# Four-layer conditioned network alternating attention with Mamba selective scans

A Trainium2 kernel in raw Bass, and a series of changes to it. Each change is traced through the code, then its result is given.

The kernel runs four layers over four blocks of 512 tokens, with attention in layers 0 and 2 and a Mamba scan in two directions in layers 1 and 3. In the scan, ACT and DVE scale the inputs of each state into `UT`, PE transposes them into PSUM, DVE scans them into `HB`, and Pool multiplies `HB` by a row of C held in `CB`. Tiles from `PAIRED` upward go through `PR` straight to a PE accumulation; lower tiles are added over two states in `PR2` by DVE before PE sums them. The sync engine reloads the two slots of `CB`, each holding two states, through `spread_c`. Counting semaphores order the steps; those in `scan_sems` start from `CREDIT`.

## The inputs

The reference program's inputs, by name, type and shape:

~~~text
x: float32 [32, 64, 256]
cond_1024: float32 [32, 256]
mask_BxS_bf0: bool [32, 64]
L0_cond_w_adaln1: float32 [512, 256]
L0_cond_b_adaln1: float32 [512]
L0_cond_w_adaln2: float32 [512, 256]
L0_cond_b_adaln2: float32 [512]
L0_cond_wq: float32 [256, 256]
L0_cond_bq: float32 [256]
L0_cond_wk: float32 [256, 256]
L0_cond_bk: float32 [256]
L0_cond_wv: float32 [256, 256]
L0_cond_bv: float32 [256]
L0_cond_wo: float32 [256, 256]
L0_cond_bo: float32 [256]
L0_cond_w1: float32 [1024, 256]
L0_cond_b1: float32 [1024]
L0_cond_w2: float32 [256, 1024]
L0_cond_b2: float32 [256]
L1_cond_norm1_w: float32 [256]
L1_cond_norm1_b: float32 [256]
L1_cond_norm2_w: float32 [256]
L1_cond_norm2_b: float32 [256]
L1_cond_adaln1_W: float32 [256, 768]
L1_cond_adaln1_b: float32 [768]
L1_cond_adaln2_W: float32 [256, 768]
L1_cond_adaln2_b: float32 [768]
L1_cond_in_proj_W: float32 [256, 1024]
L1_cond_conv_w: float32 [512, 1, 4]
L1_cond_conv_b: float32 [512]
L1_cond_x_proj_W: float32 [512, 80]
L1_cond_dt_proj_W: float32 [16, 512]
L1_cond_dt_proj_b: float32 [512]
L1_cond_A_log: float32 [512, 32]
L1_cond_Dp: float32 [512]
L1_cond_out_proj_W: float32 [512, 256]
L1_cond_w1: float32 [256, 384]
L1_cond_w2: float32 [256, 384]
L1_cond_w3: float32 [384, 256]
L2_cond_Wqkv: float32 [256, 768]
L2_cond_Wproj: float32 [256, 256]
L2_cond_bproj: float32 [256]
L2_cond_W1: float32 [256, 1024]
L2_cond_b1: float32 [1024]
L2_cond_W2: float32 [1024, 256]
L2_cond_b2: float32 [256]
L2_cond_g1: float32 [256]
L2_cond_be1: float32 [256]
L2_cond_g2: float32 [256]
L2_cond_be2: float32 [256]
L2_cond_Wada: float32 [256, 1536]
L2_cond_bada: float32 [1536]
L3_cond_adaln_mamba_w: float32 [256, 768]
L3_cond_adaln_mamba_b: float32 [768]
L3_cond_adaln_mlp_w: float32 [256, 768]
L3_cond_adaln_mlp_b: float32 [768]
L3_cond_mlp_w1: float32 [256, 512]
L3_cond_mlp_w2: float32 [256, 512]
L3_cond_mlp_w3: float32 [512, 256]
L3_cond_fwd_in_w: float32 [256, 1024]
L3_cond_fwd_xproj_w: float32 [512, 640]
L3_cond_fwd_dt_bias: float32 [512]
L3_cond_fwd_A_log: float32 [512, 64]
L3_cond_fwd_D: float32 [512]
L3_cond_fwd_out_w: float32 [512, 256]
L3_cond_bwd_in_w: float32 [256, 1024]
L3_cond_bwd_xproj_w: float32 [512, 640]
L3_cond_bwd_dt_bias: float32 [512]
L3_cond_bwd_A_log: float32 [512, 64]
L3_cond_bwd_D: float32 [512]
L3_cond_bwd_out_w: float32 [512, 256]
~~~

## The kernel

This version passes the check below. Parts that the changes do not touch are left out, as marked.

~~~python
from contextlib import ExitStack
import numpy as np
import concourse.bass as bass
from concourse import mybir
P = 128
D = 256
KC = D // P
BATCH, SEQ = 32, 64
TOKENS = BATCH * SEQ
T = 512
NBLK = TOKENS // T
BB = T // SEQ
PAIRS = BB // 2
TT = T // P
HEADS, HD = 16, 16
HPC = P // HD
MLP = 1024
DI = 512
DC = DI // P
UN = 4
PAIRED = 1
SINGLE = DC - PAIRED
Y_ORDER = [*range(PAIRED, DC), *range(PAIRED)]
ACT_TILES = 2
BASE = 8
CREDIT = 16
EPS = 1e-5
VECTORS = [
    ("L0_cond_b_adaln1", 4), ("L0_cond_b_adaln2", 4), ("L0_cond_bq", 2), ("L0_cond_bk", 2),
    ("L0_cond_bv", 2), ("L0_cond_bo", 2), ("L0_cond_b1", 8), ("L0_cond_b2", 2),
    ("L1_cond_norm1_w", 2), ("L1_cond_norm1_b", 2), ("L1_cond_norm2_w", 2), ("L1_cond_norm2_b", 2),
    ("L1_cond_adaln1_b", 6), ("L1_cond_adaln2_b", 6), ("L1_cond_conv_b", 4),
    ("L1_cond_dt_proj_b", 4), ("L1_cond_Dp", 4),
# ... lines 34 to 42 left out
VCONV = _at
NVEC = _at + 16
SITES = [
# ... lines 46 to 58 left out
SCALE, SHIFT, GATE = range(3)
ATTN = {
# ... lines 61 to 64 left out
MAMBA = {
# ... lines 66 to 68 left out
class Steps:
    def __init__(self, semaphore, names):
        self.semaphore, self.names, self.next = semaphore, names, 0
        self.place = {n: i + 1 for i, n in enumerate(names)}
        assert len(self.place) == len(names)
    def sem(self, name):
        assert self.names[self.next] == name, (self.names[self.next], name)
        self.next += 1
        return self.semaphore
    def count(self, block, name):
        return block * len(self.names) + (BASE + self.place[name])
    def previous(self, block, name):
        ahead = len(self.names) - self.place[name]
        assert ahead < BASE
        return block * len(self.names) + (BASE - ahead)
    def lead(self, name):
        return self.place[name]
    def before(self, block):
        return block * len(self.names) + BASE
def norm_steps(name):
    return [[f"{name}_mean", f"{name}_var"], [f"{name}_square", f"{name}_rstd"], [f"{name}_centred", f"{name}_h"]]
ACT_NORMS = ["next_square", "next_rstd", "ln2_square", "ln2_rstd"]
DVE_NORMS = ["ln2_centred", "next_h", "ln2_h"]
# ... lines 92 to 107 left out
def mamba_steps(cfg):
    pe, act, dve = [], [], []
    for d in range(2):
# ... lines 111 to 124 left out
        dve += [f"y{d}_{j}" for j in Y_ORDER]
        if d == 0 and not cfg["conv"]:
            pe += [f"in1_{j}" for j in range(DC)]
        if d == 1:
            pe += ["next_mean"]
            dve += ["next_centred"]
        if d == 1 or not cfg["conv"]:
            pe += [f"out{d}_{j}" for j in range(KC)]
            dve += [f"x{d}_{j}" for j in range(KC)]
    pe += ["next_var", "ln2_mean", "ln2_var"]
    act += ACT_NORMS
    dve += DVE_NORMS
    for j in range(cfg["hidden"]):
        pe += [f"gate{j}", f"up{j}"]
        act += [f"silu{j}"]
        dve += [f"glu{j}"]
    pe += ["down0", "down1"]
    dve += ["end0", "end1"]
    return pe, act, dve, []
def build(nc, a, out, c_rows):
    f32, bf16, u8 = mybir.dt.float32, mybir.dt.bfloat16, mybir.dt.uint8
    ALU, ACT, AX = mybir.AluOpType, mybir.ActivationFunctionType, mybir.AxisListType
    ds = bass.ds
    ctx = ExitStack()
    with ctx:
        def sb(name, shape, dt=f32):
            return ctx.enter_context(nc.sbuf_tensor(name, shape, dt))
        def sem(name):
            return ctx.enter_context(nc.semaphore(name))
        X = sb("x_stream", [P, KC, TOKENS])
        MOD = sb("modulation", [P, len(SITES), 3, KC, BATCH])
        VEC = sb("vectors", [P, NVEC])
        ZERO = sb("zero_col", [P, 1])
        EPSC = sb("eps_col", [P, 1])
        ONEC = sb("one_col", [P, 1])
        COND = sb("cond", [P, KC, BATCH])
        CSILU = sb("cond_silu", [P, KC, BATCH])
        IDENT = sb("ident", [P, P])
        MEAN = sb("mean_weights", [P, P])
        HMASK = sb("head_mask", [P, HPC])
        CAUSAL = sb("causal_add", [P, SEQ])
        KEYADD = sb("key_mask_add", [P, BATCH // 2, SEQ])
        KEYU8 = sb("key_mask", [P, BATCH // 2, SEQ], u8)
        ZROW = sb("zero_block", [P, T], bf16)
        IDB = sb("ident_bf", [P, P], bf16)
        A1 = sb("decay1", [P, DC, 32])
        A3 = sb("decay3", [P, 2, DC, 64])
        WA = sb("weights_a", [P, 6144])
        WC = sb("weights_c", [P, 15360])
        WORK = sb("work", [P, 21504])
        PS = ctx.enter_context(nc.psum_tensor("psum", [P, 8, T], f32))
        def region(base, at, *dims):
            n = int(np.prod(dims))
            v = base[:, at:at + n]
            if len(dims) == 1:
                return v
            names = "abcd"[:len(dims)]
            return v.rearrange(f"p ({' '.join(names)}) -> p {' '.join(names)}",
                               **{k: s for k, s in zip(names[1:], dims[1:])})
        H = H1 = sb("normed1", [P, KC, T])
        H2 = region(WORK, 0, KC, T)
        Q = region(WORK, 1024, KC, T)
        KF = region(WORK, 2048, KC, T)
        KBD = region(WORK, 3072, 2, KC, 2, HPC * SEQ)
        VBD = WORK[:, 7168:9216].rearrange("p (b h r d) -> p b h r d", b=BB, h=HEADS // 2, r=2)
        S = region(WORK, 14336, PAIRS, HEADS, SEQ)
        PT = region(WORK, 11264, 2, HEADS // 2, P)
        AO = region(WORK, 13312, KC, T)
        G = region(WORK, 14336, MLP // P, T)
        XC_A = region(WORK, 18432, KC, T)
        SQ_A = region(WORK, 19456, KC, T)
        RSTD_A = region(WORK, 20480, T)
        LN_A = (XC_A, SQ_A, RSTD_A)
        NEXT_A = (region(WORK, 3072, KC, T), region(WORK, 4096, KC, T), region(WORK, 5120, T))
        TMP_A = region(WORK, 20992, T)
        Z = region(WORK, 1024, DC, T)
        XS = region(WORK, 3072, DC, T)
        DT = region(WORK, 5120, DC, T)
        DTXT = region(WORK, 7168, TT, DI)
        UT = region(WORK, 9216, 2, TT, DI)
        DA = region(WORK, 13312, DC, T)
        HB = region(WORK, 15360, DC, T)
        PR = region(WORK, 17408, DC, T)
        BT = region(WORK, 19456, TT, 64)
        CROW = WORK[0:64, 19712:20224]
        CB = {1: region(WC, 11776, 2, 2, T), 3: region(WA, 512, 2, 2, T)}
        XC_M, SQ_M = region(WORK, 9216, KC, T), region(WORK, 10240, KC, T)
        RSTD_M, TMP_M = region(WORK, 11264, T), region(WORK, 11776, T)
        LN_M = (XC_M, SQ_M, RSTD_M)
        NEXT_M = (region(WORK, 7168, KC, T), region(WORK, 8192, KC, T), region(WORK, 12288, T))
        PR2 = {1: region(WC, 11264, PAIRED, T), 3: region(WA, 0, PAIRED, T)}
        SOFT = PR
        SG = region(WORK, 13312, 4, T)
        GLU = region(WORK, 15360, 4, T)
        XPRE = region(WC, 6656, DC, T)
        YS = region(WC, 8704, DC, T)
        DTR = region(WC, 10752, T)
# ... lines 222 to 224 left out
        WQKVO = region(WA, 0, KC, 4 * D)
        W1A, W2A = region(WA, 2048, KC, MLP), region(WA, 4096, MLP // P, D)
        W1 = dict(inp=region(WC, 0, KC, 2 * DI), rank=region(WC, 2048, DC, 16), B=region(WC, 2112, DC, 32),
                  C=region(WC, 2240, DC, 32),
                  dt=region(WC, 2624, 1, 512), out=region(WC, 3136, DC, D))
        WM1 = dict(w1=region(WC, 4160, KC, 384), w2=region(WC, 4928, KC, 384), w3=region(WC, 5696, 3, D))
        W3 = [dict(inp=region(WC, o, KC, 2 * DI), dt=region(WC, o + 2048, DC, DI), B=region(WC, o + 4096, DC, 64),
                   C=region(WC, o + 4352, DC, 64),
                   out=region(WC, o + 5120, DC, D)) for o in (0, 6144)]
        WM3 = dict(w1=region(WC, 12288, KC, 512), w2=region(WC, 13312, KC, 512), w3=region(WC, 14336, 4, D))
        ADA, at = {}, 0
        for s in SITES:
# ... lines 237 to 240 left out
        NADA = len(ADA)
        def vec(name, c):
            return ZERO[:, 0:1] if name is None else VEC[:, VCOL[name] + c:VCOL[name] + c + 1]
        dma_small, dma_ada, dma_x, dma_out = sem("dma_small"), sem("dma_ada"), sem("dma_x"), sem("dma_out")
        dma_w = [sem(f"dma_weights{l}") for l in range(4)]
# ... lines 246 to 255 left out
        for l in range(4):
            lists = attention_steps() if l in ATTN else mamba_steps(MAMBA[l])
            steps.append({e: Steps(sem(f"{e}_steps{l}"), n)
                          for e, n in zip(("pe", "act", "dve", "pool"), lists)})
        crow_out = {l: sem(f"crow_out{l}") for l in MAMBA}
        c_loaded = {l: [sem(f"c_loaded{l}_slot{s}") for s in range(2)] for l in MAMBA}
        scan_sems = {l: {n: sem(f"{n}{l}") for n in (
            "scaled_act",
            "scaled_dve",
            "input_ready",
            "decay_ready",
            "state_ready",
            "prod_ready",
            "sum_done",
            "pair_added",
            "pair_summed",
        )} for l in MAMBA}
        NSMALL = 9
        block = ctx.enter_context(nc.Block())
        @block.sync
        def _(sp):
            def load(dst, src, s):
                sp.dma_start(dst, src).then_inc(s, 16)
            kp = "(k p) n -> p k n"
            load(COND[:, :, :], a["cond_t"].rearrange(kp, p=P), dma_small)
# ... lines 281 to 297 left out
            load(W2A, a["L0_cond_w2"].rearrange(kp, p=P), dma_w[0])
            sp.wait_ge(rank_zeroed, 1)
            xp = a["L1_cond_x_proj_W"].rearrange(kp, p=P)
            load(W1["inp"], a["L1_cond_in_proj_W"].rearrange(kp, p=P), dma_w[1])
# ... lines 302 to 306 left out
            for n in ("w1", "w2", "w3"):
                load(WM1[n], a[f"L1_cond_{n}"].rearrange(kp, p=P), dma_w[1])
            sp.wait_ge(steps[0]["dve"].semaphore, steps[0]["dve"].before(NBLK))
            load(WQKVO[:, :, 0:3 * D], a["L2_cond_Wqkv"].rearrange(kp, p=P), dma_w[2])
            load(WQKVO[:, :, 3 * D:4 * D], a["L2_cond_Wproj"].rearrange(kp, p=P), dma_w[2])
            load(W1A, a["L2_cond_W1"].rearrange(kp, p=P), dma_w[2])
            load(W2A, a["L2_cond_W2"].rearrange(kp, p=P), dma_w[2])
            def spread_c(l, b, d):
                N, ss = MAMBA[l]["states"], scan_sems[l]
                r = b * 2 + d
                sp.wait_ge(steps[l]["dve"].semaphore, steps[l]["dve"].count(b, f"C{d}"))
                sp.dma_start(c_rows[d, 0:N, :], CROW[0:N, :]).then_inc(crow_out[l], 16)
                with sp.Fori(0, N // UN) as i:
                    sp.wait_ge(crow_out[l], r * 16 + 16)
                    for s in range(2):
                        sp.wait_ge(ss["prod_ready"], (r * N + i * UN + 2 * s - 2) * DC + CREDIT)
                        sp.dma_start(CB[l][:, s, :, :],
                                     c_rows[d, ds(i * UN + 2 * s, 2), :].unsqueeze(0).broadcast_to([P, 2, T])
                                     ).then_inc(c_loaded[l][s], 16)
            with sp.Fori(0, NBLK) as b:
                for d in range(2):
                    spread_c(1, b, d)
            sp.wait_ge(steps[1]["dve"].semaphore, steps[1]["dve"].before(NBLK))
            for w, pre in zip(W3, ("fwd_", "bwd_")):
                xp = a[f"L3_cond_{pre}xproj_w"].rearrange(kp, p=P)
                load(w["inp"], a[f"L3_cond_{pre}in_w"].rearrange(kp, p=P), dma_w[3])
# ... lines 333 to 336 left out
            for n in ("w1", "w2", "w3"):
                load(WM3[n], a[f"L3_cond_mlp_{n}"].rearrange(kp, p=P), dma_w[3])
            with sp.Fori(0, NBLK) as b:
                for d in range(2):
                    spread_c(3, b, d)
                sp.wait_ge(steps[3]["dve"].semaphore, steps[3]["dve"].count(b, "end1"))
                sp.dma_start(out.rearrange(kp, p=P)[:, :, ds(b * T, T)], X[:, :, ds(b * T, T)]).then_inc(dma_out, 16)
            sp.wait_ge(dma_out, 16 * NBLK)
        NW = [6, 9, 4, 2 * 5 + 3]
        @block.tensor
        def _(pe):
# ... lines 348 to 364 left out
            for l in range(4):
                st = steps[l]
                mine = st["pe"]
                pe.sem_inc(mine.semaphore, BASE)
                if l in MAMBA:
                    for n in ("input_ready", "sum_done", "pair_summed"):
# ... lines 371 to 376 left out
                def average(bank, moving, done):
                    for k in range(KC):
                        last = nc.tensor.matmul(PS[:, bank, :], MEAN[:, :], moving[k],
                                                start=(k == 0), stop=(k == KC - 1))
                    last.then_inc(done, 1)
                LN, NEXT = (LN_A, NEXT_A) if l in ATTN else (LN_M, NEXT_M)
# ... lines 383 to 386 left out
                with pe.Fori(0, NBLK) as b:
                    def after(engine, name):
                        pe.wait_ge(st[engine].semaphore, st[engine].count(b, name))
                    pe.wait_ge(st["dve"].semaphore, st["dve"].previous(b, "next_h"))
                    def next_mean(bank):
                        nxt = ((b + 1) % NBLK) * T
                        average(bank, [X[:, k, ds(nxt, T)] for k in range(KC)], mine.sem("next_mean"))
                    def norms(bank, next_bank, ready):
                        after("act", "next_square")
                        average(next_bank + 1, [NEXT[1][:, k, :] for k in range(KC)], mine.sem("next_var"))
                        after("dve", ready)
                        average(bank, [X[:, k, ds(b * T, T)] for k in range(KC)], mine.sem("ln2_mean"))
                        after("act", "ln2_square")
                        average(bank + 1, [LN[1][:, k, :] for k in range(KC)], mine.sem("ln2_var"))
                    def linear(name, psum, weights, moving, chunks):
                        for k in range(chunks):
                            last = nc.tensor.matmul(psum, weights[k], moving[k],
                                                    start=(k == 0), stop=(k == chunks - 1))
                        last.then_inc(mine.sem(name), 1)
# ... lines 406 to 426 left out
                        def score(p):
                            after("pool", f"kbd{p}")
                            if p >= 2:
                                after("dve", f"sub{p - 2}")
                            for c in range(KC):
                                for r in range(2):
                                    o = (2 * p + r) * SEQ
                                    last = nc.tensor.matmul(
                                        PS[64 * r:64 * r + 64, 2 * (p % 2) + c, :], Q[:, c, o:o + SEQ],
                                        KBD[:, p % 2, c, r, :], start=True, stop=True)
                            last.then_inc(mine.sem(f"score{p}"), 1)
# ... lines 438 to 489 left out
                    N = cfg["states"]
                    hs = [H1[:, k, :] for k in range(KC)]
                    h2 = [H2[:, k, :] for k in range(KC)]
                    def project_in(d, chunks):
                        for j in chunks:
                            linear(f"in{d}_{j}", PS[:, (4 + j) % 8, :],
                                   [(W1 if l == 1 else W3[d])["inp"][:, k, j * P:(j + 1) * P] for k in range(KC)],
                                   hs, KC)
                    for d in range(2):
# ... lines 499 to 532 left out
                        for j in range(DC):
                            if j % 2 == 0:
                                after("dve", f"dtx{d}_{j // 2}")
                            for t in range(TT):
                                last = nc.tensor.transpose(PS[:, 4 + t, j * P:(j + 1) * P],
                                                           HB[:, j, t * P:(t + 1) * P], IDENT[:, :])
                        last.then_inc(mine.sem(f"dtx{d}"), 1)
                        runc = (b * 2 + d) * (N * DC) + CREDIT
                        run_act = (b * 2 + d) * (N * ACT_TILES) + CREDIT
                        run_dve = (b * 2 + d) * (N * (TT - ACT_TILES)) + CREDIT
                        run_pair = (b * 2 + d) * (N // 2 * PAIRED) + CREDIT
                        after("act", f"dtx{d}")
                        after("dve", f"dtxt{d}")
                        for j in range(DC):
                            nc.tensor.matmul(PS[:, j, :], IDB[:, :], ZROW[:, :], start=True, stop=False)
                        def transpose_input(n, j, parity):
                            if j == 0:
                                pe.wait_ge(ss["scaled_act"], run_act + (n + 1) * ACT_TILES)
                                pe.wait_ge(ss["scaled_dve"], run_dve + (n + 1) * (TT - ACT_TILES))
                            pe.wait_ge(ss["state_ready"], runc + n * DC + (j + 1 - DC))
                            for t in range(TT):
                                last = nc.tensor.transpose(PS[:, 4 + j, t * P:(t + 1) * P],
                                                           UT[:, parity, t, j * P:(j + 1) * P], IDENT[:, :])
                            last.then_inc(ss["input_ready"], 1)
                        def add_up(n, j, final):
                            pe.wait_ge(ss["prod_ready"], runc + n * DC + (j + 1))
                            nc.tensor.matmul(PS[:, j, :], IDENT[:, :], PR[:, j, :], start=False,
                                             stop=final).then_inc(ss["sum_done"], 1)
                        def add_up_pair(pair, j, final):
                            pe.wait_ge(ss["pair_added"], run_pair + pair * PAIRED + (j + 1))
                            nc.tensor.matmul(PS[:, j, :], IDENT[:, :], PR2[l][:, j, :], start=False,
                                             stop=final).then_inc(ss["pair_summed"], 1)
                        for j in range(DC):
                            transpose_input(0, j, 0)
                        def states(i, final):
                            for k in range(UN):
                                n = i * UN + k
                                more = not (final and k == UN - 1)
                                for j in range(DC):
                                    if more:
                                        transpose_input(n + 1, j, (k + 1) % 2)
                                    if j >= PAIRED:
                                        add_up(n, j, not more)
                                if k % 2:
                                    for j in range(PAIRED):
                                        add_up_pair(i * (UN // 2) + k // 2, j, not more)
                        with pe.Fori(0, N // UN - 1) as i:
                            states(i, False)
                        states(N // UN - 1, True)
                        pe.wait_ge(ss["state_ready"], runc + N * DC)
                        if d == 1:
                            next_mean(6)
                        elif not cfg["conv"]:
                            project_in(1, range(DC))
                        if d == 1 or not cfg["conv"]:
                            last = [None] * KC
                            for k in Y_ORDER:
                                after("dve", f"y{d}_{k}")
                                for c in range(KC):
                                    last[c] = nc.tensor.matmul(PS[:, 2 + 2 * d + c, :], w["out"][:, k, c * P:(c + 1) * P],
                                                               HB[:, k, :], start=(k == Y_ORDER[0]),
                                                               stop=(k == Y_ORDER[-1]))
                            for c in range(KC):
                                last[c].then_inc(mine.sem(f"out{d}_{c}"), 1)
                    m = WM1 if l == 1 else WM3
                    norms(0, 6, "x1_1")
                    after("dve", "ln2_h")
# ... lines 600 to 611 left out
        def _(act):
            f = nc.scalar.activation
            EXP_LN, GELU, SILU = 6, 10, 18
            def tables(which):
                act.add_instruction(mybir.InstLoadActFuncSet(
                    name=nc.get_next_instruction_name(), engine=act.engine, act_func_set_id=which, ins=[], outs=[]))
# ... lines 618 to 624 left out
            for l in range(4):
                st = steps[l]
                mine = st["act"]
                act.sem_inc(mine.semaphore, BASE)
                if l in MAMBA:
                    ss = scan_sems[l]
                    for n in ("scaled_act", "decay_ready"):
                        act.sem_inc(ss[n], CREDIT)
                def square(xc, sq, done):
                    f(sq, xc, ACT.Square).then_inc(done, 1)
                def rsqrt(bank, rstd, done):
                    f(rstd, PS[:, bank, :], ACT.Ln, bias=EPSC[:, 0:1])
                    act.drain()
                    f(rstd, rstd, ACT.Exp, scale=-0.5).then_inc(done, 1)
                LN, NEXT = (LN_A, NEXT_A) if l in ATTN else (LN_M, NEXT_M)
# ... lines 640 to 647 left out
                with act.Fori(0, NBLK) as b:
                    def after(engine, name):
                        act.wait_ge(st[engine].semaphore, st[engine].count(b, name))
                    def norms(bank, next_bank):
                        after("dve", "next_centred")
                        square(NEXT[0], NEXT[1], mine.sem("next_square"))
                        after("pe", "next_var")
                        rsqrt(next_bank + 1, NEXT[2], mine.sem("next_rstd"))
                        after("dve", "ln2_centred")
                        square(LN[0], LN[1], mine.sem("ln2_square"))
                        after("pe", "ln2_var")
                        rsqrt(bank + 1, LN[2], mine.sem("ln2_rstd"))
# ... lines 660 to 675 left out
                        def exps(p):
                            after("dve", f"sub{p}")
                            f(S[:, p, :, :], S[:, p, :, :], ACT.Exp).then_inc(mine.sem(f"exp{p}"), 1)
# ... lines 679 to 700 left out
                    N = cfg["states"]
                    for d in range(2):
# ... lines 703 to 745 left out
                        with act.Fori(0, N // UN) as i:
                            for k in range(UN):
                                n = i * UN + k
                                act.wait_ge(ss["input_ready"], runc + n * DC - DC)
                                for t in range(ACT_TILES):
                                    f(UT[:, k % 2, t, :], DTXT[:, t, :], ACT.Copy,
                                      scale=BT[:, t, ds(n, 1)]).then_inc(ss["scaled_act"], 1)
                                for j in range(DC):
                                    act.wait_ge(ss["state_ready"], runc + n * DC + (j + 1 - DC))
                                    seqs = DA[:, j, :].rearrange("p (b s) -> p b s", s=SEQ)
                                    dts = DT[:, j, :].rearrange("p (b s) -> p b s", s=SEQ)
# ... lines 757 to 764 left out
        def _(dve):
# ... lines 766 to 772 left out
            v.tensor_copy(IDB[:, :], IDENT[:, :])
            v.tensor_scalar(KEYADD[:, :, :], KEYU8[:, :, :], -3e38, 10.0, ALU.mult, ALU.mult).then_inc(const_ready, 1)
            dve.wait_ge(decay_exp, 1)
            v.tensor_scalar(A1[:, :, :], A1[:, :, :], -1.0, None, ALU.mult)
# ... lines 777 to 779 left out
            for i, s in enumerate(SITES):
                for kind, first in enumerate((s["scale"], s["shift"], s["gate"])):
                    if first is not None:
                        o = (i * 3 + kind) * KC * BATCH
                        c = VCOL[s["b"]] + first
# ... lines 785 to 791 left out
            for i, s in enumerate(SITES):
                if s["norm"]:
                    wcol, bcol = (VEC[:, VCOL[n]:VCOL[n] + KC].unsqueeze(2).broadcast_to([P, KC, BATCH])
                                  for n in s["norm"])
                    v.tensor_tensor(TMP_A[:, 0:KC * BATCH].rearrange("p (c n) -> p c n", c=KC),
                                    MOD[:, i, SCALE, :, :], bcol, ALU.mult)
                    dve.drain()
                    v.tensor_tensor(MOD[:, i, SHIFT, :, :], MOD[:, i, SHIFT, :, :],
                                    TMP_A[:, 0:KC * BATCH].rearrange("p (c n) -> p c n", c=KC), ALU.add)
                    v.tensor_tensor(MOD[:, i, SCALE, :, :], MOD[:, i, SCALE, :, :], wcol, ALU.mult)
                    dve.drain()
            v.tensor_copy(ZERO[:, :], ZERO[:, :]).then_inc(mods_ready, 1)
            for l in range(4):
                st = steps[l]
                mine = st["dve"]
                if l in MAMBA:
                    for n in ("scaled_dve", "state_ready", "pair_added"):
                        dve.sem_inc(scan_sems[l][n], CREDIT)
                if l == 0:
                    dve.wait_ge(dma_x, 16 * NBLK)
                def seqs(ap):
                    return ap.rearrange("p (b s) -> p b s", s=SEQ)
                def modulation(site, kind, c, b):
                    return MOD[:, site, kind, c, ds(b * BB, BB)].unsqueeze(2).broadcast_to([P, BB, SEQ])
                def centre(bank, xc, b, done):
                    for c in range(KC):
                        last = v.tensor_tensor(xc[:, c, :], X[:, c, ds(b * T, T)], PS[:, bank, :], ALU.subtract)
                    last.then_inc(done, 1)
                def scale_norm(site, xc, h, b):
                    for c in range(KC):
                        v.tensor_tensor(seqs(h[:, c, :]), seqs(xc[:, c, :]), modulation(site, SCALE, c, b), ALU.mult)
                def modulate(site, rstd, h, b, done):
                    for c in range(KC):
                        v.tensor_tensor(h[:, c, :], h[:, c, :], rstd, ALU.mult)
                    dve.drain()
                    for c in range(KC):
                        last = v.tensor_tensor(seqs(h[:, c, :]), seqs(h[:, c, :]), modulation(site, SHIFT, c, b),
                                               ALU.add)
                    last.then_inc(done, 1)
                LN, NEXT = (LN_A, NEXT_A) if l in ATTN else (LN_M, NEXT_M)
# ... lines 832 to 840 left out
                dve.drain()
                dve.sem_inc(mine.semaphore, BASE)
                with dve.Fori(0, NBLK) as b:
                    def after(engine, name):
                        dve.wait_ge(st[engine].semaphore, st[engine].count(b, name))
                    def xblk(c):
                        return X[:, c, ds(b * T, T)]
                    def mod(site, kind, c):
                        return modulation(site, kind, c, b)
                    nxt = (b + 1) % NBLK
                    def next_centre(bank):
                        after("pe", "next_mean")
                        centre(bank, NEXT[0], nxt, mine.sem("next_centred"))
                        dve.drain()
                        scale_norm(2 * l, NEXT[0], H1, nxt)
                    def norms(bank):
                        after("pe", "ln2_mean")
                        centre(bank, LN[0], b, mine.sem("ln2_centred"))
                        dve.drain()
                        scale_norm(2 * l + 1, LN[0], H2, b)
                        after("act", "next_rstd")
                        modulate(2 * l, NEXT[2], H1, nxt, mine.sem("next_h"))
                        after("act", "ln2_rstd")
                        modulate(2 * l + 1, LN[2], H2, b, mine.sem("ln2_h"))
                    def residual(name, c, bank, bias, site, tmp):
                        if site is None:
                            v.scalar_tensor_tensor(out=xblk(c), in0=PS[:, bank, :], scalar=bias, in1=xblk(c),
                                                   op0=ALU.add, op1=ALU.add).then_inc(mine.sem(name), 1)
                            return
                        v.scalar_tensor_tensor(out=seqs(tmp), in0=seqs(PS[:, bank, :]), scalar=bias,
                                               in1=mod(site, GATE, c), op0=ALU.add, op1=ALU.mult)
                        dve.drain()
                        v.tensor_tensor(xblk(c), xblk(c), tmp, ALU.add).then_inc(mine.sem(name), 1)
                        dve.drain()
                    if l in ATTN:
# ... lines 876 to 890 left out
                        def normalise(p):
                            s = S[:, p, :, :]
                            after("act", f"exp{p}")
                            v.reduce_sum(sm[:, :], s, AX.X)
                            dve.drain()
                            v.reciprocal(mx2[:, :], sm[:, :])
                            dve.drain()
                            v.tensor_tensor(s, s, mx2[:, :].unsqueeze(2).broadcast_to([P, HEADS, SEQ]),
                                            ALU.mult).then_inc(mine.sem(f"norm{p}"), 1)
                            dve.drain()
                        dve.drain()
# ... lines 902 to 917 left out
                    N = cfg["states"]
                    for d in range(2):
# ... lines 920 to 951 left out
                        for h in range(2):
# ... lines 953 to 955 left out
                            dve.drain()
                            v.tensor_tensor(HB[:, two, :], DT[:, two, :], XS[:, two, :],
                                            ALU.mult).then_inc(mine.sem(f"dtx{d}_{h}"), 1)
                        first = 0 if d == 0 else SEQ - 1
                        v.memset(DA.rearrange("p j (b s) -> p (j b) s", s=SEQ)[:, :, first:first + 1], 0.0)
                        dve.drain()
                        after("pe", f"dtx{d}")
                        for t in range(ACT_TILES, TT):
                            last = v.tensor_copy(DTXT[:, t, :], PS[:, 4 + t, :])
                        last.then_inc(mine.sem(f"dtxt{d}"), 1)
                        dve.drain()
                        after("act", f"B{d}")
                        runc = (b * 2 + d) * (N * DC) + CREDIT
                        def scale_input(n, parity):
                            dve.wait_ge(ss["input_ready"], runc + n * DC - DC)
                            for t in range(ACT_TILES, TT):
                                v.tensor_scalar(UT[:, parity, t, :], DTXT[:, t, :], BT[:, t, ds(n, 1)], None,
                                                ALU.mult).then_inc(ss["scaled_dve"], 1)
                        def states(i, final):
                            for k in range(UN):
                                n = i * UN + k
                                for j in range(DC):
                                    dve.wait_ge(ss["input_ready"], runc + n * DC + (j + 1))
                                    dve.wait_ge(ss["decay_ready"], runc + n * DC + (j + 1))
                                    dve.wait_ge(ss["prod_ready"], runc + n * DC + (j + 1 - DC))
                                    step = slice(None, None, -1) if d else slice(None)
                                    v.tensor_tensor_scan(HB[:, j, step], DA[:, j, step], PS[:, 4 + j, step],
                                                         0.0, ALU.mult, ALU.add).then_inc(ss["state_ready"], 1)
                                    if j == 0 and not (final and k == UN - 1):
                                        scale_input(n + 1, (k + 1) % 2)
                                    if k % 2 and 0 <= j - (DC - PAIRED) < PAIRED:
                                        add_pair(n, j - (DC - PAIRED))
                        def add_pair(n, j):
                            dve.wait_ge(ss["prod_ready"], runc + n * DC + (j + 1))
                            v.tensor_tensor(PR2[l][:, j, :], PR2[l][:, j, :], PR[:, j, :],
                                            ALU.add).then_inc(ss["pair_added"], 1)
                        scale_input(0, 0)
                        with dve.Fori(0, N // UN - 1) as i:
                            states(i, False)
                        states(N // UN - 1, True)
                        into = YS if l == 1 and d == 0 else HB
                        dve.drain()
                        for j in Y_ORDER:
                            if j == PAIRED:
                                dve.wait_ge(ss["sum_done"], (b * 2 + d) * (N * SINGLE) + (CREDIT + N * SINGLE))
                            elif j == 0:
                                dve.wait_ge(ss["pair_summed"],
                                            (b * 2 + d) * (N // 2 * PAIRED) + (CREDIT + N // 2 * PAIRED))
                            last = v.scalar_tensor_tensor(out=into[:, j, :], in0=XS[:, j, :], scalar=vec(skip, j),
                                                          in1=PS[:, j, :], op0=ALU.mult, op1=ALU.add)
                            if l == 1 and d == 0:
                                last.then_inc(mine.sem(f"y{d}_{j}"), 1)
                        dve.drain()
                        if l == 1 and d == 0:
                            continue
                        if l == 1:
                            for j in range(DC):
                                v.tensor_tensor(HB[:, j, :], HB[:, j, :], YS[:, j, :], ALU.add)
                            dve.drain()
                        for j in Y_ORDER:
                            v.tensor_tensor(HB[:, j, :], HB[:, j, :], Z[:, j, :],
                                            ALU.mult).then_inc(mine.sem(f"y{d}_{j}"), 1)
                        if d == 1:
                            next_centre(6)
# ... lines 1020 to 1023 left out
                    for j in range(cfg["hidden"]):
                        after("pe", f"up{j}")
                        after("act", f"silu{j}")
                        v.tensor_tensor(GLU[:, j, :], SG[:, j, :], PS[:, 2 * j + 1, :],
                                        ALU.mult).then_inc(mine.sem(f"glu{j}"), 1)
                    for c in range(KC):
                        after("pe", f"down{c}")
# ... lines 1031 to 1033 left out
        def _(pool):
# ... lines 1035 to 1042 left out
            pool.sem_inc(const_ready, 1)
            pool.wait_ge(mods_psum, 1)
            g.memset(W1["dt"], 0.0)
            g.memset(DTR, 0.0)
            pool.drain()
            pool.sem_inc(rank_zeroed, 1)
            for l in range(4):
                st = steps[l]
                mine = st["pool"]
                pool.sem_inc(mine.semaphore, BASE)
                if l == 2:
                    pool.wait_ge(steps[1]["dve"].semaphore, steps[1]["dve"].before(NBLK))
                    g.memset(VBD, 0.0).then_inc(vbd_zeroed, 1)
                if l in MAMBA:
                    pool.sem_inc(scan_sems[l]["prod_ready"], CREDIT)
                with pool.Fori(0, NBLK) as b:
                    if l in ATTN:
                        pool.wait_ge(st["act"].semaphore, st["act"].count(b, "k1"))
                        for p in range(PAIRS):
                            if p >= 2:
                                pool.wait_ge(st["pe"].semaphore, st["pe"].count(b, f"score{p - 2}"))
                            for c in range(KC):
                                for r in range(2):
                                    o = (2 * p + r) * SEQ
                                    last = g.tensor_tensor(
                                        KBD[:, p % 2, c, r, :].rearrange("p (h m) -> p h m", m=SEQ),
                                        KF[:, c, o:o + SEQ].unsqueeze(1).broadcast_to([P, HPC, SEQ]),
                                        HMASK[:, :].unsqueeze(2).broadcast_to([P, HPC, SEQ]), ALU.mult)
                            last.then_inc(mine.sem(f"kbd{p}"), 1)
                        continue
                    cfg, ss = MAMBA[l], scan_sems[l]
                    N = cfg["states"]
                    for d in range(2):
                        run_c = (b * 2 + d) * (N // UN * 16) + 16
                        runc = (b * 2 + d) * (N * DC) + CREDIT
                        run_single = (b * 2 + d) * (N * SINGLE) + CREDIT
                        run_pair = (b * 2 + d) * (N // 2 * PAIRED) + CREDIT
                        with pool.Fori(0, N // UN) as i:
                            for k in range(UN):
                                n = i * UN + k
                                if k % 2 == 0:
                                    pool.wait_ge(c_loaded[l][k // 2], run_c + i * 16)
                                for j in range(DC):
                                    pool.wait_ge(ss["state_ready"], runc + n * DC + (j + 1))
                                    into = PR[:, j, :]
                                    if j >= PAIRED:
                                        pool.wait_ge(ss["sum_done"], run_single + n * SINGLE + (j + 1 - DC))
                                    elif k % 2 == 0:
                                        pool.wait_ge(ss["pair_added"],
                                                     run_pair + (i * (UN // 2) + k // 2) * PAIRED + (j + 1 - PAIRED))
                                    else:
                                        pool.wait_ge(ss["pair_summed"],
                                                     run_pair + (i * (UN // 2) + k // 2) * PAIRED + (j + 1 - PAIRED))
                                        into = PR2[l][:, j, :]
                                    g.tensor_tensor(into, HB[:, j, :], CB[l][:, k // 2, k % 2, :],
                                                    ALU.mult).then_inc(ss["prod_ready"], 1)
_TRANSPOSED = ("L0_cond_w_adaln1", "L0_cond_w_adaln2", "L0_cond_wq", "L0_cond_wk", "L0_cond_wv",
               "L0_cond_wo", "L0_cond_w1", "L0_cond_w2")
_PLAIN = ("L1_cond_adaln1_W", "L1_cond_adaln2_W", "L1_cond_in_proj_W", "L1_cond_x_proj_W", "L1_cond_dt_proj_W",
# ... lines 1102 to 1106 left out
def kernel(**inputs):
# ... lines 1108 to 1122 left out
    for name, value in laid.items():
        value = np.ascontiguousarray(value)
        feeds[f"in_{name}"] = value
        aps[name] = nc.dram_tensor(f"in_{name}", value.shape, mybir.dt.from_np(value.dtype), kind="ExternalInput").ap()
    out = nc.dram_tensor("out_t", (D, TOKENS), mybir.dt.float32, kind="ExternalOutput").ap()
    c_rows = nc.dram_tensor("c_rows", (2, 64, T), mybir.dt.float32, kind="Internal").ap()
# ... lines 1129 to 1132 left out
~~~

## The check

Each version is built for the chip and then run in the instruction-level simulator with its race detector on. The run must end, and the outputs must be finite and agree with the reference within bounds. A version can fail by a data race (a PSUM bank conflict among them), a semaphore race, a deadlock, NaN or inf, wrong values, a read of memory that it has not written, or a refusal by the build. The simulator fills memory that was never written with NaN and refuses most reads of bytes that still belong to an earlier tile.

## Change 1, to the kernel above

~~~diff
--- before.py
+++ after.py
@@ -319,7 +319,7 @@
                 with sp.Fori(0, N // UN) as i:
                     sp.wait_ge(crow_out[l], r * 16 + 16)
                     for s in range(2):
-                        sp.wait_ge(ss["prod_ready"], (r * N + i * UN + 2 * s - 2) * DC + CREDIT)
+                        sp.wait_ge(ss["pair_summed"], (r * (N // 2) + i * (UN // 2) + s - 1) * PAIRED + CREDIT)
                         sp.dma_start(CB[l][:, s, :, :],
                                      c_rows[d, ds(i * UN + 2 * s, 2), :].unsqueeze(0).broadcast_to([P, 2, T])
                                      ).then_inc(c_loaded[l][s], 16)
~~~

The change makes `spread_c` wait on `pair_summed`, counted per pair of states, instead of `prod_ready` before it reloads a slot of `CB[l]`. Two things are to be checked: whether the awaited `pair_summed` count implies that Pool's products of all `DC` tiles have finished reading that slot, and whether the `s - 1` threshold names the last pair that used the slot and is reachable from `CREDIT`.

With `PAIRED = 1`, PE raises `pair_summed` once per pair, in `add_up_pair`, which follows `add_up` for tiles 1, 2 and 3 of the odd state. The last of these waits for `prod_ready` at `runc + n * DC + 4`. Pool attaches one increment to each `g.tensor_tensor`, four per state, so that count needs every product of both states. PE passes its waits in program order, so the matmul that raises `pair_summed` is not issued while a product still reads the pair's slot.

In group `i`, slot `s` carries pair `2i + s`. Its last user was pair `2i + s - 2`, and `i * (UN // 2) + s - 1` counts exactly the pairs through it.

In the first group the thresholds are 15 and 16. Pool's first odd-state wait also asks `pair_summed` for 16 before any pair is summed, so the credit covers both. `N // 2` is even, so slots keep their parity across runs. Before summing a pair PE transposes the next state's inputs, which wait on scaling and on the current scan, not on the next load of `CB`. No circle arises.

Verdict: it passes the check.

Result: the version passed the check.

## Change 2, to the kernel above

~~~diff
--- before.py
+++ after.py
@@ -18,10 +18,11 @@
 DI = 512
 DC = DI // P
 UN = 4
-PAIRED = 1
+PAIRED = 2
 SINGLE = DC - PAIRED
+VECTOR_PRODUCTS = 1
 Y_ORDER = [*range(PAIRED, DC), *range(PAIRED)]
-ACT_TILES = 2
+ACT_TILES = 3
 BASE = 8
 CREDIT = 16
 EPS = 1e-5
@@ -141,6 +142,11 @@
     pe += ["down0", "down1"]
     dve += ["end0", "end1"]
     return pe, act, dve, []
+def products(states, run, group, k, j):
+    per_pair = 2 * DC - VECTOR_PRODUCTS
+    assert k % 2 == 0 or j < 0 or j >= VECTOR_PRODUCTS
+    return ((run * (states // 2) + group * (UN // 2)) * per_pair
+            + (k // 2 * per_pair + (k % 2) * (DC - VECTOR_PRODUCTS) + (j + 1) + CREDIT))
 def build(nc, a, out, c_rows):
     f32, bf16, u8 = mybir.dt.float32, mybir.dt.bfloat16, mybir.dt.uint8
     ALU, ACT, AX = mybir.AluOpType, mybir.ActivationFunctionType, mybir.AxisListType
~~~

The change sets `PAIRED` to 2 and `ACT_TILES` to 3, and adds the constant `VECTOR_PRODUCTS` and a function `products` that nothing calls yet. Two things are to be checked: whether the tiles of `PR2[l]` share no columns with `CB[l]`, and whether every wait on `scaled_act` and `scaled_dve` agrees with the tiles that each engine scales.

`PR2[1]` is `region(WC, 11264, PAIRED, T)`, so two tiles cover columns 11264 to 12287, while `CB[1]` begins at 11776. Tile 1 of `PR2[1]` is therefore row 0 of slot 0, the even state's C row. Pool reads that row for all four tiles of state 0 and writes over it at state 1, tile 1. Before the write it waits for `pair_summed` at the credit and for `state_ready`. The scan behind that `state_ready` asked for `prod_ready` at `runc + 2`, which covers tiles 0 and 1 of state 0. Nothing covers the reads by tiles 2 and 3, so this is a data race.

The GPSIMD page of the Trainium skill has each core finish its share before the next instruction, so a chip keeps this pair in order. The overlap still does harm: `spread_c` reloads slot 0 on `prod_ready` alone and can overwrite `PR2` before `add_up_pair` reads it. That reload needs all of state 1's products, so it comes later.

ACT raises `scaled_act` three times per state and DVE `scaled_dve` once. PE's `ACT_TILES` and `TT - ACT_TILES` agree.

Verdict: it fails with a data race.

Result: the version failed with a data race.

~~~text
RaceCondition: Single-core race (core 0)
WRITE(weights_c) without proper synchronization with prior op READ(weights_c) which is Pool instruction #83, but this WRITE is only synchronized with Pool instructions through #81.
Prior Instruction I-8007 :  PL TensorTensor wait:S[sum_done1]>=R[Pool_tmp_7997] out=[dt.float32@work_set+18944:[[21504, 128], [1, 512]]] in=[dt.float32@work_set+16896:[[21504, 128], [1, 512]], dt.float32@weights_c_set+11776:[[15360, 128], [1, 512]]] op=AluOpType.mult  update:S[prod_ready1]++1
Current Instruction I-8023 :  PL TensorTensor wait:S[pair_summed1]>=R[Pool_tmp_7977] out=[dt.float32@weights_c_set+11776:[[15360, 128], [1, 512]]] in=[dt.float32@work_set+15872:[[21504, 128], [1, 512]], dt.float32@weights_c_set+12288:[[15360, 128], [1, 512]]] op=AluOpType.mult  update:S[prod_ready1]++1
~~~

## Change 3, to the kernel above

~~~diff
--- before.py
+++ after.py
@@ -18,7 +18,7 @@
 DI = 512
 DC = DI // P
 UN = 4
-PAIRED = 1
+PAIRED = 2
 SINGLE = DC - PAIRED
 Y_ORDER = [*range(PAIRED, DC), *range(PAIRED)]
 ACT_TILES = 2
~~~

The change raises `PAIRED` from 1 to 2, so two tiles per state are summed in pairs through `PR2` and `SINGLE` becomes 2. Two things are to be checked: whether the waits on `pair_added`, `pair_summed` and `sum_done` match the increments made per pair and per state, and whether both tiles of `PR2[l]` lie outside the columns of `CB[l]`.

DVE calls `add_pair` when `j - (DC - PAIRED)` is 0 or 1, so `pair_added` gains two per pair. PE asks for `pair * PAIRED + (j + 1)` and raises `pair_summed` twice per pair. `add_up` runs for tiles 2 and 3, so `sum_done` gains `SINGLE`, or two, per state. Pool's offsets `j + 1 - PAIRED` and `j + 1 - DC` name the same tile one pair or one state earlier. The counts agree.

`PR2[1]` starts at column 11264 and now spans 1024 columns, but `CB[1]` starts at 11776. The second tile of `PR2[1]` lies on the first C row of slot 0. Pool multiplies state 0 by that row four times, then writes its state 1, tile 1 product there. That write waits for the scan of the same tile, and the scan waited for `prod_ready` at `runc + 4 + 2 - 4`, two products of state 0. The other two reads are unordered with the write: a data race.

Each Q7 core keeps its own order, so a chip survives this pair alone. It is not safe from the slot's reload, which waits for `prod_ready` and not for `pair_summed`.

Verdict: it fails with a data race.

Result: the version failed with a data race.

~~~text
RaceCondition: Single-core race (core 0)
WRITE(weights_c) without proper synchronization with prior op READ(weights_c) which is Pool instruction #83, but this WRITE is only synchronized with Pool instructions through #81.
Prior Instruction I-7991 :  PL TensorTensor wait:S[sum_done1]>=R[Pool_tmp_7981] out=[dt.float32@work_set+18944:[[21504, 128], [1, 512]]] in=[dt.float32@work_set+16896:[[21504, 128], [1, 512]], dt.float32@weights_c_set+11776:[[15360, 128], [1, 512]]] op=AluOpType.mult  update:S[prod_ready1]++1
Current Instruction I-8007 :  PL TensorTensor wait:S[pair_summed1]>=R[Pool_tmp_7961] out=[dt.float32@weights_c_set+11776:[[15360, 128], [1, 512]]] in=[dt.float32@work_set+15872:[[21504, 128], [1, 512]], dt.float32@weights_c_set+12288:[[15360, 128], [1, 512]]] op=AluOpType.mult  update:S[prod_ready1]++1
~~~

## Change 4, to the kernel above

This one passes the check and is taken as given; some later changes start from it.

~~~diff
--- before.py
+++ after.py
@@ -207,7 +207,7 @@
         PR = region(WORK, 17408, DC, T)
         BT = region(WORK, 19456, TT, 64)
         CROW = WORK[0:64, 19712:20224]
-        CB = {1: region(WC, 11776, 2, 2, T), 3: region(WA, 512, 2, 2, T)}
+        CB = {1: region(WC, 11264 + PAIRED * T, 2, 2, T), 3: region(WA, PAIRED * T, 2, 2, T)}
         XC_M, SQ_M = region(WORK, 9216, KC, T), region(WORK, 10240, KC, T)
         RSTD_M, TMP_M = region(WORK, 11264, T), region(WORK, 11776, T)
         LN_M = (XC_M, SQ_M, RSTD_M)
~~~

## Change 5, on top of change 1

~~~diff
--- before.py
+++ after.py
@@ -18,10 +18,11 @@
 DI = 512
 DC = DI // P
 UN = 4
-PAIRED = 1
+PAIRED = 2
 SINGLE = DC - PAIRED
+VECTOR_PRODUCTS = 1
 Y_ORDER = [*range(PAIRED, DC), *range(PAIRED)]
-ACT_TILES = 2
+ACT_TILES = 3
 BASE = 8
 CREDIT = 16
 EPS = 1e-5
@@ -141,6 +142,11 @@
     pe += ["down0", "down1"]
     dve += ["end0", "end1"]
     return pe, act, dve, []
+def products(states, run, group, k, j):
+    per_pair = 2 * DC - VECTOR_PRODUCTS
+    assert k % 2 == 0 or j < 0 or j >= VECTOR_PRODUCTS
+    return ((run * (states // 2) + group * (UN // 2)) * per_pair
+            + (k // 2 * per_pair + (k % 2) * (DC - VECTOR_PRODUCTS) + (j + 1) + CREDIT))
 def build(nc, a, out, c_rows):
     f32, bf16, u8 = mybir.dt.float32, mybir.dt.bfloat16, mybir.dt.uint8
     ALU, ACT, AX = mybir.AluOpType, mybir.ActivationFunctionType, mybir.AxisListType
@@ -207,7 +213,7 @@
         PR = region(WORK, 17408, DC, T)
         BT = region(WORK, 19456, TT, 64)
         CROW = WORK[0:64, 19712:20224]
-        CB = {1: region(WC, 11776, 2, 2, T), 3: region(WA, 512, 2, 2, T)}
+        CB = {1: region(WC, 11264 + PAIRED * T, 2, 2, T), 3: region(WA, PAIRED * T, 2, 2, T)}
         XC_M, SQ_M = region(WORK, 9216, KC, T), region(WORK, 10240, KC, T)
         RSTD_M, TMP_M = region(WORK, 11264, T), region(WORK, 11776, T)
         LN_M = (XC_M, SQ_M, RSTD_M)
@@ -266,6 +272,7 @@
             "decay_ready",
             "state_ready",
             "prod_ready",
+            "prod_vector",
             "sum_done",
             "pair_added",
             "pair_summed",
@@ -554,8 +561,8 @@
                                 last = nc.tensor.transpose(PS[:, 4 + j, t * P:(t + 1) * P],
                                                            UT[:, parity, t, j * P:(j + 1) * P], IDENT[:, :])
                             last.then_inc(ss["input_ready"], 1)
-                        def add_up(n, j, final):
-                            pe.wait_ge(ss["prod_ready"], runc + n * DC + (j + 1))
+                        def add_up(i, k, j, final):
+                            pe.wait_ge(ss["prod_ready"], products(N, b * 2 + d, i, k, j))
                             nc.tensor.matmul(PS[:, j, :], IDENT[:, :], PR[:, j, :], start=False,
                                              stop=final).then_inc(ss["sum_done"], 1)
                         def add_up_pair(pair, j, final):
@@ -572,7 +579,7 @@
                                     if more:
                                         transpose_input(n + 1, j, (k + 1) % 2)
                                     if j >= PAIRED:
-                                        add_up(n, j, not more)
+                                        add_up(i, k, j, not more)
                                 if k % 2:
                                     for j in range(PAIRED):
                                         add_up_pair(i * (UN // 2) + k // 2, j, not more)
@@ -805,7 +812,7 @@
                 st = steps[l]
                 mine = st["dve"]
                 if l in MAMBA:
-                    for n in ("scaled_dve", "state_ready", "pair_added"):
+                    for n in ("scaled_dve", "state_ready", "prod_vector", "pair_added"):
                         dve.sem_inc(scan_sems[l][n], CREDIT)
                 if l == 0:
                     dve.wait_ge(dma_x, 16 * NBLK)
@@ -966,6 +973,7 @@
                         dve.drain()
                         after("act", f"B{d}")
                         runc = (b * 2 + d) * (N * DC) + CREDIT
+                        run_vector = (b * 2 + d) * (N // 2 * VECTOR_PRODUCTS) + CREDIT
                         def scale_input(n, parity):
                             dve.wait_ge(ss["input_ready"], runc + n * DC - DC)
                             for t in range(ACT_TILES, TT):
@@ -977,7 +985,12 @@
                                 for j in range(DC):
                                     dve.wait_ge(ss["input_ready"], runc + n * DC + (j + 1))
                                     dve.wait_ge(ss["decay_ready"], runc + n * DC + (j + 1))
-                                    dve.wait_ge(ss["prod_ready"], runc + n * DC + (j + 1 - DC))
+                                    if k % 2 or j >= VECTOR_PRODUCTS:
+                                        dve.wait_ge(ss["prod_ready"], products(N, b * 2 + d, i, k - 1, j))
+                                    else:
+                                        dve.wait_ge(ss["prod_vector"], run_vector
+                                                    + (i * (UN // 2) + k // 2) * VECTOR_PRODUCTS
+                                                    + (j + 1 - VECTOR_PRODUCTS))
                                     step = slice(None, None, -1) if d else slice(None)
                                     v.tensor_tensor_scan(HB[:, j, step], DA[:, j, step], PS[:, 4 + j, step],
                                                          0.0, ALU.mult, ALU.add).then_inc(ss["state_ready"], 1)
~~~

The change sets `PAIRED` to 2 and `ACT_TILES` to 3, moves `CB`, and rewrites the waits of `add_up` and the scan to use `products` and `prod_vector`. Two things are to be checked: whether `products` counts the increments of `prod_ready` that Pool actually makes, and whether an instruction raises `prod_vector` far enough for each scan's wait to pass.

Pool's loop is untouched: each state makes `DC` = 4 increments of `prod_ready`, eight per pair. `products` uses `per_pair = 2 * DC - VECTOR_PRODUCTS`, which is 7, and places the first pair's odd-state tiles one count too low. In the first run state 0 takes the count from 16 to 20, and tiles 0, 1 and 2 of state 1 take it to 21, 22 and 23. PE's `add_up` for state 1, tile 2 waits for 3 + 3 + 16 = 22.

That wait passes on the product of tile 1. PE's preceding `transpose_input` waited for the scan of state 1, tile 2, which only lets Pool begin that product. The matmul therefore reads `PR[:, 2, :]` with nothing ordering it after Pool's write: a data race, in which a chip can add the previous state's product again.

`prod_vector` is created here, and the only line that raises it adds `CREDIT`. The scan of tile 0 at even `k` asks for 16 in the first pair and 17 in the second, so DVE would also stop at state 2. PE's read needs none of state 2's scans, so the race is met first.

Verdict: it fails with a data race.

Result: the version failed with a data race.

~~~text
RaceCondition: Single-core race (core 0)
READ(work) without proper synchronization with prior op WRITE(work) which is Pool instruction #86, but this READ is only synchronized with Pool instructions through #85.
Prior Instruction I-8336 :  PL TensorTensor wait:S[sum_done1]>=R[Pool_tmp_8333] out=[dt.float32@work_set+18432:[[21504, 128], [1, 512]]] in=[dt.float32@work_set+16384:[[21504, 128], [1, 512]], dt.float32@weights_c_set+12800:[[15360, 128], [1, 512]]] op=AluOpType.mult  update:S[prod_ready1]++1
Current Instruction I-1052 :  PE Matmult wait:S[prod_ready1]>=R[PE_tmp_1049] out=[dt.float32@psum_set+1024:[[4096, 128], [1, 512]]] in=[dt.float32@work_set+18432:[[21504, 128], [1, 512]], dt.float32@ident_set:[[128, 128], [1, 128]]] start_tensor_calc=False stop_tensor_calc=False tile_size=(128, 128) tile_position=(0, 0)  update:S[sum_done1]++1
~~~

## Change 6, on top of change 4

~~~diff
--- before.py
+++ after.py
@@ -18,10 +18,11 @@
 DI = 512
 DC = DI // P
 UN = 4
-PAIRED = 1
+PAIRED = 2
 SINGLE = DC - PAIRED
+VECTOR_PRODUCTS = 1
 Y_ORDER = [*range(PAIRED, DC), *range(PAIRED)]
-ACT_TILES = 2
+ACT_TILES = 3
 BASE = 8
 CREDIT = 16
 EPS = 1e-5
@@ -141,6 +142,11 @@
     pe += ["down0", "down1"]
     dve += ["end0", "end1"]
     return pe, act, dve, []
+def products(states, run, group, k, j):
+    per_pair = 2 * DC - VECTOR_PRODUCTS
+    assert k % 2 == 0 or j < 0 or j >= VECTOR_PRODUCTS
+    return ((run * (states // 2) + group * (UN // 2)) * per_pair
+            + (k // 2 * per_pair + (k % 2) * (DC - VECTOR_PRODUCTS) + (j + 1) + CREDIT))
 def build(nc, a, out, c_rows):
     f32, bf16, u8 = mybir.dt.float32, mybir.dt.bfloat16, mybir.dt.uint8
     ALU, ACT, AX = mybir.AluOpType, mybir.ActivationFunctionType, mybir.AxisListType
@@ -266,6 +272,7 @@
             "decay_ready",
             "state_ready",
             "prod_ready",
+            "prod_vector",
             "sum_done",
             "pair_added",
             "pair_summed",
@@ -319,7 +326,7 @@
                 with sp.Fori(0, N // UN) as i:
                     sp.wait_ge(crow_out[l], r * 16 + 16)
                     for s in range(2):
-                        sp.wait_ge(ss["prod_ready"], (r * N + i * UN + 2 * s - 2) * DC + CREDIT)
+                        sp.wait_ge(ss["pair_summed"], (r * (N // 2) + i * (UN // 2) + s - 1) * PAIRED + CREDIT)
                         sp.dma_start(CB[l][:, s, :, :],
                                      c_rows[d, ds(i * UN + 2 * s, 2), :].unsqueeze(0).broadcast_to([P, 2, T])
                                      ).then_inc(c_loaded[l][s], 16)
@@ -554,8 +561,8 @@
                                 last = nc.tensor.transpose(PS[:, 4 + j, t * P:(t + 1) * P],
                                                            UT[:, parity, t, j * P:(j + 1) * P], IDENT[:, :])
                             last.then_inc(ss["input_ready"], 1)
-                        def add_up(n, j, final):
-                            pe.wait_ge(ss["prod_ready"], runc + n * DC + (j + 1))
+                        def add_up(i, k, j, final):
+                            pe.wait_ge(ss["prod_ready"], products(N, b * 2 + d, i, k, j))
                             nc.tensor.matmul(PS[:, j, :], IDENT[:, :], PR[:, j, :], start=False,
                                              stop=final).then_inc(ss["sum_done"], 1)
                         def add_up_pair(pair, j, final):
@@ -572,7 +579,7 @@
                                     if more:
                                         transpose_input(n + 1, j, (k + 1) % 2)
                                     if j >= PAIRED:
-                                        add_up(n, j, not more)
+                                        add_up(i, k, j, not more)
                                 if k % 2:
                                     for j in range(PAIRED):
                                         add_up_pair(i * (UN // 2) + k // 2, j, not more)
@@ -805,7 +812,7 @@
                 st = steps[l]
                 mine = st["dve"]
                 if l in MAMBA:
-                    for n in ("scaled_dve", "state_ready", "pair_added"):
+                    for n in ("scaled_dve", "state_ready", "prod_vector", "pair_added"):
                         dve.sem_inc(scan_sems[l][n], CREDIT)
                 if l == 0:
                     dve.wait_ge(dma_x, 16 * NBLK)
@@ -966,6 +973,7 @@
                         dve.drain()
                         after("act", f"B{d}")
                         runc = (b * 2 + d) * (N * DC) + CREDIT
+                        run_vector = (b * 2 + d) * (N // 2 * VECTOR_PRODUCTS) + CREDIT
                         def scale_input(n, parity):
                             dve.wait_ge(ss["input_ready"], runc + n * DC - DC)
                             for t in range(ACT_TILES, TT):
@@ -983,10 +991,25 @@
                                                          0.0, ALU.mult, ALU.add).then_inc(ss["state_ready"], 1)
                                     if j == 0 and not (final and k == UN - 1):
                                         scale_input(n + 1, (k + 1) % 2)
+                                    if k % 2 and j == max(VECTOR_PRODUCTS, 1):
+                                        for c in range(VECTOR_PRODUCTS):
+                                            multiply_odd(i, k, c)
                                     if k % 2 and 0 <= j - (DC - PAIRED) < PAIRED:
-                                        add_pair(n, j - (DC - PAIRED))
-                        def add_pair(n, j):
-                            dve.wait_ge(ss["prod_ready"], runc + n * DC + (j + 1))
+                                        add_pair(i, k, j - (DC - PAIRED))
+                        def multiply_odd(i, k, j):
+                            dve.wait_ge(ss["state_ready"], runc + (i * UN + k) * DC + (j + 1))
+                            dve.wait_ge(c_loaded[l][k // 2], (b * 2 + d) * (N // UN * 16) + i * 16 + 16)
+                            dve.wait_ge(ss["pair_summed"], (b * 2 + d) * (N // 2 * PAIRED)
+                                        + (i * (UN // 2) + k // 2) * PAIRED + (CREDIT + j + 1 - PAIRED))
+                            v.tensor_tensor(PR2[l][:, j, :], HB[:, j, :], CB[l][:, k // 2, 1, :],
+                                            ALU.mult).then_inc(ss["prod_vector"], 1)
+                        def add_pair(i, k, j):
+                            q = k
+                            if j < VECTOR_PRODUCTS:
+                                q = k - 1
+                                dve.wait_ge(ss["prod_vector"], run_vector
+                                            + (i * (UN // 2) + k // 2) * VECTOR_PRODUCTS + (j + 1))
+                            dve.wait_ge(ss["prod_ready"], products(N, b * 2 + d, i, q, j))
                             v.tensor_tensor(PR2[l][:, j, :], PR2[l][:, j, :], PR[:, j, :],
                                             ALU.add).then_inc(ss["pair_added"], 1)
                         scale_input(0, 0)
@@ -1084,6 +1107,8 @@
                                     pool.wait_ge(c_loaded[l][k // 2], run_c + i * 16)
                                 for j in range(DC):
                                     pool.wait_ge(ss["state_ready"], runc + n * DC + (j + 1))
+                                    if k % 2 and j < VECTOR_PRODUCTS:
+                                        continue
                                     into = PR[:, j, :]
                                     if j >= PAIRED:
                                         pool.wait_ge(ss["sum_done"], run_single + n * SINGLE + (j + 1 - DC))
~~~

The change sets `PAIRED` to 2, moves one odd-state product per pair from Pool to DVE's `multiply_odd`, and recounts `prod_ready` through `products`. Two things are to be checked: whether `pair_summed` holds back the reload of `CB[l]` until both Pool and `multiply_odd` have read it, and whether the scan's `runc + n * DC + (j + 1 - DC)` wait matches Pool's increments of `prod_ready`.

PE issues `add_up_pair` after `add_up` of the odd state's tile 3, whose `products` value is seven per pair plus the credit. Seven is what Pool makes, since `continue` skips tile 0 of each odd state. `add_up_pair` also waits for `pair_added`, and `add_pair` for tile 0 waited for `prod_vector`, which `multiply_odd` raises. `spread_c` counts pairs through the slot's last user, so the reload follows both readers.

The scan's wait still counts four products per state and falls one further out of step with every pair. In the first run, state 5, tile 1 asks for 34, and Pool can supply 16 + 14 + 4 = 34. State 7, tile 1 asks for 16 + 28 + 2 - 4 = 42. Three pairs and the four products of state 6 give 16 + 21 + 4 = 41.

Pool skips tile 0 of state 7. Its next increment is the product of state 7, tile 1, and for that it waits for `state_ready` at 16 + 28 + 2 = 46. DVE has made 45, and the scan that would make 46 is the one waiting for 42. Pool waits for DVE and DVE for Pool: deadlock.

Verdict: it deadlocks.

Result: the version deadlocked.

~~~text
DeadlockException: Deadlock detected!
simulate(): machine quiescent with 14 timeline(s) still parked — deadlock:
  Core 0: PL waits for DVE, DVE waits for PL.
  The program has branches, so an instruction said to be still to come may never run.
  Core 0: PL is stuck at I-8545 (EventSemaphore, just before kernel.py:1122): state_ready1 (Sem153) is 45 and must be >= 46. DVE I-5754 (TensorScalarPtr, kernel.py:990) adds 1 on each pass of its loop, and DVE is stuck in that loop at I-5957; 63 more instructions would add to it.
  Core 0: DVE is stuck at I-5957 (TensorScalarPtr, kernel.py:990): prod_ready1 (Sem154) is 41 and must be >= 42. PL I-8436 (TensorTensor, kernel.py:1122) adds 1 on each pass of its loop, and PL is stuck in that loop at I-8545; 27 more instructions would add to it.
[cut]
~~~

## Change 7, on top of change 4

~~~diff
--- before.py
+++ after.py
@@ -20,8 +20,9 @@
 UN = 4
 PAIRED = 1
 SINGLE = DC - PAIRED
+VECTOR_PRODUCTS = 1
 Y_ORDER = [*range(PAIRED, DC), *range(PAIRED)]
-ACT_TILES = 2
+ACT_TILES = 3
 BASE = 8
 CREDIT = 16
 EPS = 1e-5
@@ -266,6 +267,7 @@
             "decay_ready",
             "state_ready",
             "prod_ready",
+            "prod_vector",
             "sum_done",
             "pair_added",
             "pair_summed",
@@ -320,6 +322,7 @@
                     sp.wait_ge(crow_out[l], r * 16 + 16)
                     for s in range(2):
                         sp.wait_ge(ss["prod_ready"], (r * N + i * UN + 2 * s - 2) * DC + CREDIT)
+                        sp.wait_ge(ss["pair_added"], (r * (N // 2) + i * (UN // 2) + s - 1) * PAIRED + CREDIT)
                         sp.dma_start(CB[l][:, s, :, :],
                                      c_rows[d, ds(i * UN + 2 * s, 2), :].unsqueeze(0).broadcast_to([P, 2, T])
                                      ).then_inc(c_loaded[l][s], 16)
@@ -805,7 +808,7 @@
                 st = steps[l]
                 mine = st["dve"]
                 if l in MAMBA:
-                    for n in ("scaled_dve", "state_ready", "pair_added"):
+                    for n in ("scaled_dve", "state_ready", "prod_vector", "pair_added"):
                         dve.sem_inc(scan_sems[l][n], CREDIT)
                 if l == 0:
                     dve.wait_ge(dma_x, 16 * NBLK)
@@ -966,6 +969,7 @@
                         dve.drain()
                         after("act", f"B{d}")
                         runc = (b * 2 + d) * (N * DC) + CREDIT
+                        run_vector = (b * 2 + d) * (N // 2 * VECTOR_PRODUCTS) + CREDIT
                         def scale_input(n, parity):
                             dve.wait_ge(ss["input_ready"], runc + n * DC - DC)
                             for t in range(ACT_TILES, TT):
@@ -978,14 +982,33 @@
                                     dve.wait_ge(ss["input_ready"], runc + n * DC + (j + 1))
                                     dve.wait_ge(ss["decay_ready"], runc + n * DC + (j + 1))
                                     dve.wait_ge(ss["prod_ready"], runc + n * DC + (j + 1 - DC))
+                                    if k % 2 == 0 and j < VECTOR_PRODUCTS:
+                                        dve.wait_ge(ss["prod_vector"], run_vector
+                                                    + (i * (UN // 2) + k // 2) * VECTOR_PRODUCTS
+                                                    + (j + 1 - VECTOR_PRODUCTS))
                                     step = slice(None, None, -1) if d else slice(None)
                                     v.tensor_tensor_scan(HB[:, j, step], DA[:, j, step], PS[:, 4 + j, step],
                                                          0.0, ALU.mult, ALU.add).then_inc(ss["state_ready"], 1)
                                     if j == 0 and not (final and k == UN - 1):
                                         scale_input(n + 1, (k + 1) % 2)
+                                    if k % 2 and j == max(VECTOR_PRODUCTS, 1):
+                                        for c in range(VECTOR_PRODUCTS):
+                                            multiply_odd(i, k, c)
                                     if k % 2 and 0 <= j - (DC - PAIRED) < PAIRED:
-                                        add_pair(n, j - (DC - PAIRED))
-                        def add_pair(n, j):
+                                        add_pair(i, k, j - (DC - PAIRED))
+                        def multiply_odd(i, k, j):
+                            dve.wait_ge(ss["state_ready"], runc + (i * UN + k) * DC + (j + 1))
+                            dve.wait_ge(c_loaded[l][k // 2], (b * 2 + d) * (N // UN * 16) + i * 16 + 16)
+                            dve.wait_ge(ss["pair_summed"], (b * 2 + d) * (N // 2 * PAIRED)
+                                        + (i * (UN // 2) + k // 2) * PAIRED + (CREDIT + j + 1 - PAIRED))
+                            v.tensor_tensor(PR2[l][:, j, :], HB[:, j, :], CB[l][:, k // 2, 1, :],
+                                            ALU.mult).then_inc(ss["prod_vector"], 1)
+                        def add_pair(i, k, j):
+                            n = i * UN + k
+                            if j < VECTOR_PRODUCTS:
+                                n = n - 1
+                                dve.wait_ge(ss["prod_vector"], run_vector
+                                            + (i * (UN // 2) + k // 2) * VECTOR_PRODUCTS + (j + 1))
                             dve.wait_ge(ss["prod_ready"], runc + n * DC + (j + 1))
                             v.tensor_tensor(PR2[l][:, j, :], PR2[l][:, j, :], PR[:, j, :],
                                             ALU.add).then_inc(ss["pair_added"], 1)
@@ -1084,6 +1107,9 @@
                                     pool.wait_ge(c_loaded[l][k // 2], run_c + i * 16)
                                 for j in range(DC):
                                     pool.wait_ge(ss["state_ready"], runc + n * DC + (j + 1))
+                                    if k % 2 and j < VECTOR_PRODUCTS:
+                                        pool.sem_inc(ss["prod_ready"], 1)
+                                        continue
                                     into = PR[:, j, :]
                                     if j >= PAIRED:
                                         pool.wait_ge(ss["sum_done"], run_single + n * SINGLE + (j + 1 - DC))
~~~

The change moves tile 0's odd-state product from Pool to DVE's `multiply_odd`, with Pool issuing a `pool.sem_inc` on `prod_ready` in its place. Two things are to be checked: whether a `prod_ready` count that includes that increment still means every earlier Pool product has completed, and whether `spread_c` reloads `CB[l]` only after Pool and `multiply_odd` have read it.

In the first run state 0's products raise `prod_ready` to 17, 18, 19 and 20, each on completion. At state 1, tile 0, Pool executes `pool.sem_inc(ss["prod_ready"], 1)`. The PSUM page of the Trainium skill says that the sequencer runs such an operation once earlier instructions are dispatched, without their completion. Its guard is `state_ready` at 21, and the scan behind that waited for `prod_ready` at 17 and for `transpose_input(1, 0, ...)`, which PE issues before `add_up` of state 0, tile 1.

That `add_up` waits for 18, meant as the product of tile 1. The product of tile 0 and the bare increment reach 18 as well, while tile 1's product is still in flight. PE could then read `PR[:, 1, :]` too early. The count no longer names a product: a semaphore race that a chip can meet.

For the reload, a pair makes eight increments, seven of them on products, and `spread_c` asks for all eight. The next bare increment stands behind a scan that needs one more than that total. `pair_added` follows `add_pair`, which waited for `prod_vector` from `multiply_odd`. The reload is held correctly.

Verdict: it fails with a semaphore race.

Result: the version failed with a semaphore race.

~~~text
SemaphoreRace: Pool (I-8333) increments semaphore 154:prod_ready1 from 20 to 21 and is not ordered after PE (I-1033)'s wait for it >= 18, which can be met by Pool (I-8311) (incremented it to 18) and also by this update: on hardware the wait may pass after either.
~~~
